# A change to a kernel

A Trainium2 kernel in raw Bass. Each change is traced through the code before it is run; then its result is given, and at the end why.

## The inputs

From the reference program:

~~~python
kernel_name = 'mk_decoder_postln_d2_seqx_r4_847a3f'
~~~

The reference program's inputs, by name, type and shape:

~~~text
x: float32 [16, 128, 512]
ctx_512: float32 [16, 128, 128]
L0_attn_wq: float32 [512, 512]
L0_attn_bq: float32 [512]
L0_attn_wk: float32 [128, 512]
L0_attn_bk: float32 [128]
L0_attn_wv: float32 [128, 512]
L0_attn_bv: float32 [128]
L0_attn_wo: float32 [512, 512]
L0_attn_bo: float32 [512]
L0_xattn_Wq: float32 [2048, 512]
L0_xattn_w_kc_q: float32 [16, 128, 384]
L0_xattn_w_kc_kv: float32 [16, 128, 128]
L0_xattn_W_qr: float32 [16, 384, 64]
L0_xattn_W_kr: float32 [16, 128, 64]
L0_xattn_Wo: float32 [512, 2048]
L0_ffn_w1: float32 [1408, 512]
L0_ffn_w2: float32 [1408, 512]
L0_ffn_w3: float32 [512, 1408]
L1_attn_Wqkv: float32 [512, 1536]
L1_attn_bqkv: float32 [1536]
L1_attn_Wout: float32 [512, 512]
L1_attn_bout: float32 [512]
L1_attn_slopes: float32 [16]
L1_xattn_Wq: float32 [512, 512]
L1_xattn_Wkv_expand: float32 [1024, 128]
L1_xattn_Wout: float32 [512, 512]
L1_ffn_gate_weight: float32 [8, 512]
L1_ffn_gate_up_weights: float32 [8, 704, 512]
L1_ffn_down_weights: float32 [8, 512, 352]
L1_ffn_shared_gate_up: float32 [1408, 512]
L1_ffn_shared_down: float32 [512, 704]
~~~

## The kernel

This version passes the check below. Parts that the changes do not touch are left out, as marked.

~~~python
import concourse.bass as bass
from concourse import mybir
from contextlib import ExitStack
F32 = mybir.dt.float32
F32R = mybir.dt.float32r
U32 = mybir.dt.uint32
ALU = mybir.AluOpType
ACT = mybir.ActivationFunctionType
AX = mybir.AxisListType.X
P = 128
B = 16
DM = 512
C = DM // P
GT = 4
G = B // GT
N = GT * P
H = 16
D = DM // H
KV = 4
XH = 16
XR = 64
# ... lines 22 to 24 left out
E = 8
SN = P
MOST = B * P // SN
TILES = (2 * B * P - E) // SN + E
SLOTS = TILES * SN
F1 = 352
NE = E + 2
FT = [128, 128, 96]
# ... lines 33 to 39 left out
class Transposer:
    def __init__(self, S, xth, xtl, sem, bank_of):
        self.S, self.xth, self.xtl, self.bank_of = S, xth, xtl, bank_of
        self.full, self.hi, self.lo = sem("xt_full"), sem("xt_hi"), sem("xt_lo")
    def on_pe(self, pe, t):
        S = self.S
        for c in range(C):
            m = pe.transpose(S.bank[self.bank_of(t)][:, c * P:(c + 1) * P], S.X[:, t, c * P:(c + 1) * P], S.ident[:, :])
        m.then_inc(self.full, 1)
    def on_act(self, act, t):
        act.wait_ge(self.full, t + 1)
        act.activation(self.xth[:, :, t * P:(t + 1) * P], four(self.S.bank[self.bank_of(t)]), ACT.Copy).then_inc(self.hi, 1)
    def on_dve(self, dve, t):
        dve.wait_ge(self.hi, t + 1)
        cols = slice(t * P, (t + 1) * P)
        dve.tensor_tensor(self.xtl[:, :, cols], four(self.S.bank[self.bank_of(t)]), f32(self.xth[:, :, cols]),
                          ALU.subtract).then_inc(self.lo, 1)
class Chain:
    def __init__(self, eng, sem):
        self.eng, self.sem, self.base, self.k = eng, sem, 0, 0
# ... lines 60 to 63 left out
    def link(self, ins):
        self.eng.wait_ge(self.sem, self.mark(ins))
# ... lines 66 to 69 left out
def products(pe, out, wh, wl, xh, xl, first, last, **kw):
    pe.matmul(out, wh, xh, start=first, stop=False, **kw)
    pe.matmul(out, wh, xl, start=False, stop=False, **kw)
    return pe.matmul(out, wl, xh, start=False, stop=last, **kw)
class Phase:
# ... lines 75 to 78 left out
    def sb(self, name, shape, dt=F32):
        return self.ctx.enter_context(self.nc.sbuf_tensor(f"{self.name}_{name}", shape, dt))
    def sem(self, name):
        self.sems.append(self.ctx.enter_context(self.nc.semaphore(f"{self.name}_{name}")))
        return self.sems[-1]
# ... lines 84 to 109 left out
def f32(ap):
    return ap.bitcast(F32)
def norm_stats(dve, ch, row, st, S):
    dve.tensor_copy(st.spare[:, 0:1], S.mhalf[:, :])
    ch.link(dve.bn_stats(out=st.six[:, :], in_=row))
    dve.tensor_copy(st.spare[:, 1:2], S.mhalf[:, :])
    ch.link(dve.bn_aggr(out=st.mv[:, :], in_=st.six[:, :]))
# ... lines 117 to 126 left out
        sb, sem = phase.sb, phase.sem
# ... lines 128 to 160 left out
            zeros = sb("zeros", [P, DM])
# ... lines 162 to 614 left out
def latent_phase(nc, S, w):
    T = XH // 2
# ... lines 617 to 620 left out
    with Phase(nc, "latent") as phase:
        sb, sem = phase.sb, phase.sem
# ... lines 623 to 657 left out
        first = heads(0)[1:] + folds(0, 1) + heads(0)[:1] + folds(2) + ks(0, 0, 1, 2, 3) + folds(3) + qs(0, 0) + folds(4, 5, 6, 7) + qs(0, 1)
# ... lines 659 to 863 left out
        def _(pe):
            for e in plan:
# ... lines 866 to 901 left out
                elif what == "k":
# ... lines 903 to 905 left out
                    for t in range(2):
                        cols = slice((2 * i + t) * P, (2 * i + t + 1) * P)
# ... lines 908 to 941 left out
                elif what in ("out0", "out1"):
# ... lines 943 to 948 left out
                    for j in range(4):
                        cols = slice(j * P, (j + 1) * P)
# ... lines 951 to 957 left out
def ternary_ffn_phase(nc, S, w):
    J = NF0
    with Phase(nc, "ternary") as phase:
        sb, sem = phase.sb, phase.sem
        xth, xtl = sb("xth", [P, C, B * P], F32R), sb("xtl", [P, C, B * P], F32R)
        RB = 3
        raw = sb("raw", [P, RB, 3, DM])
# ... lines 965 to 967 left out
        sg, hf = sb("sg", [P, 2, N]), sb("hf", [P, 2, N])
        hh, hl = sb("hh", [P, 2, N], F32R), sb("hl", [P, 2, N], F32R)
        st = [Stats(sb, i) for i in range(GT)]
        gate, up, yb = S.bank[0:2], S.bank[2:4], S.bank[4:8]
        raw_in = [sem(f"raw_in{b}") for b in range(RB)]
        summed, total, thr_done = sem("summed"), sem("total"), sem("thr_done")
        below_done, quant = sem("below_done"), sem("quant")
        gate_full, up_full, sig_done = sem("gate_full"), sem("up_full"), sem("sig_done")
        hf_done, hh_done, hl_done = sem("hf_done"), sem("hh_done"), sem("hl_done")
# ... lines 977 to 980 left out
        xt = Transposer(S, xth, xtl, sem, lambda t: t if t < 2 * GT else 2 + t % 2)
# ... lines 982 to 987 left out
        def _(sp):
# ... lines 989 to 993 left out
        def _(pool):
# ... lines 995 to 1008 left out
        def _(act):
            for t in range(GT):
                xt.on_act(act, t)
            def body(g, first):
                for j in range(J + 1):
# ... lines 1014 to 1021 left out
                    if j >= 1:
                        act.wait_ge(hf_done, g * J + j)
                        if j >= 3:
                            act.wait_ge(down_done, g * (J * GT) + (j - 2) * GT)
                        act.activation(hh[:, (j - 1) % 2, :], hf[:, (j - 1) % 2, :], ACT.Copy).then_inc(hh_done, 1)
            over_tokens(act, body)
        @block.vector
        def _(dve):
            ch = Chain(dve, dve_chain)
            dve.tensor_reduce(tot[:, :], S.tern_part[:, :].rearrange("p (g m) -> p m g", m=3), AX,
                              ALU.add).then_inc(summed, 1)
            dve.wait_ge(total, 1)
            for m in range(3):
                for s in range(2):
                    sign = 0.5 if s == 0 else -0.5
                    dve.tensor_scalar(thr[:, m, s:s + 1], yb[0][:, m:m + 1], sign / (F0 * DM), sign * 1e-8,
                                      ALU.mult, ALU.add).then_inc(thr_done, 1)
            dve.wait_ge(thr_done, 6)
            def compare(j):
                for m in range(3):
                    dve.wait_ge(below_done, 3 * j + m + 1)
                    dve.scalar_tensor_tensor(out=wq[:, j, m, :], in0=raw[:, j % RB, m, :], scalar=thr[:, m, 0:1],
                                             in1=below[:, m, :], op0=ALU.is_gt, op1=ALU.subtract).then_inc(quant, 1)
# ... lines 1045 to 1053 left out
            def body(g, first):
                if not first:
                    ch.turn(0, g - 1, 2 * GT)
                for j in range(J + 1):
# ... lines 1058 to 1062 left out
                    if j < J:
                        dve.wait_ge(sig_done, g * J + (j + 1))
                        dve.wait_ge(up_full, g * J + (j + 1))
                        if j >= 2:
                            dve.wait_ge(hh_done, g * J + (j - 1))
                        dve.tensor_tensor(hf[:, j % 2, :], sg[:, j % 2, :], up[j % 2][:, :], ALU.mult).then_inc(hf_done, 1)
                    if j >= 1:
                        q = (j - 1) % 2
                        dve.wait_ge(hh_done, g * J + j)
                        dve.tensor_tensor(hl[:, q, :], hf[:, q, :], f32(hh[:, q, :]), ALU.subtract).then_inc(hl_done, 1)
# ... lines 1073 to 1078 left out
                for i in range(GT):
                    row = S.X[:, g * GT + i, :]
                    dve.wait_ge(down_done, g * (J * GT) + ((J - 1) * GT + i + 1))
                    dve.tensor_tensor(row, row, yb[i][:, :], ALU.add).then_inc(y_free, 1)
# ... lines 1083 to 1090 left out
        def _(pe):
            pe.wait_ge(summed, 1)
            pe.matmul(yb[0][:, 0:3], S.ones_f[:, :], tot[:, :], start=True, stop=True).then_inc(total, 1)
            for t in range(GT):
                xt.on_pe(pe, t)
            pe.wait_ge(xt.lo, GT)
            pe.wait_ge(thr_done, 6)
            def body(g, first):
                toks = bass.ds(g * N, N)
                def ups(dst, m, j):
                    if first:
                        pe.wait_ge(quant, 3 * j + m + 1)
                    for c in range(C):
                        for n, x in enumerate((xth, xtl)):
                            a = pe.matmul(dst[:, :], wq[:, j, m, c * P:(c + 1) * P], x[:, c, toks],
                                          start=c == 0 and n == 0, stop=c == C - 1 and n == 1)
                    return a
                def down(j):
                    pe.wait_ge(hl_done, g * J + (j + 1))
# ... lines 1110 to 1116 left out
                for j in range(J):
                    if j >= 2:
                        pe.wait_ge(sig_done, g * J + (j - 1))
                    ups(gate[j % 2], 0, j).then_inc(gate_full, 1)
                    if j >= 2:
                        pe.wait_ge(hf_done, g * J + (j - 1))
                    if first:
                        for t in beside[j]:
                            xt.on_pe(pe, t)
                        if j == 2:
                            pe.wait_ge(xt.lo, 2 * GT)
                    if j >= 2:
                        down(j - 2)
                    if first and j >= 2 and beside[j]:
                        pe.wait_ge(xt.lo, beside[j][-1] + 1)
                    ups(up[j % 2], 1, j).then_inc(up_full, 1)
                down(J - 2)
                down(J - 1)
                if first:
                    pe.wait_ge(xt.lo, B)
# ... lines 1137 to 1146 stand in the diff
        xtl = sb("xtl", [P, C, B * P], F32R)
# ... lines 1148 to 1155 stand in the diff
        low, high = sb("low", [P, B]), sb("high", [P, B])
        mx, rec = sb("mx", [P, B]), sb("rec", [P, B])
        route = sb("route", [P, MOST + E * E + TILES])
        scratch = sb("scratch", [P, 3, P])
        before, past = scratch[:, 0, :], scratch[:, :, :].rearrange("p a n -> p (a n)")[:, 0:TILES * E].rearrange("p (i e) -> p i e", e=E)
        given, slot = (scratch[:, k, :].rearrange("p (t e) -> p t e", e=E) for k in (1, 2))
        count, tiles, start, end = (sb(n, [P, E]) for n in ("count", "tiles", "start", "end"))
        pairs = sb("pairs", [P, E, MOST])
        posf, owner = sb("posf", [P, 2, B]), sb("owner", [P, TILES])
        turns = sb("turns", [P, 2, TILES])
        gate, up, yb = S.bank[0:2], S.bank[2:4], S.bank[4:8]
# ... lines 1167 to 1173 stand in the diff
        hf_done, hh_done, hl_done = sem("hf_done"), sem("hh_done"), sem("hl_done")
# ... lines 1175 to 1186 stand in the diff
            else:
                with eng.Fori(0, G // 2) as m:
                    yield m
        def over_experts(eng, body):
            for s in range(2):
                body(s, s == 1)
        @block.sync
        def _(sp):
# ... lines 1195 to 1203 stand in the diff
            pool.wait_ge(slots_done, 1)
            for t in range(B):
                for k in range(2):
                    at = bass.IndirectOffsetOnAxis(ap=S.pos[:, k * B + t:k * B + t + 1], axis=0)
                    pool.indirect_dma_start(S.x_slots, at, S.X[:, t, :], None).then_inc(scattered, 16)
                if t % GT == GT - 1:
# ... lines 1210 to 1228 stand in the diff
                        if q >= 1:
# ... lines 1230 to 1263 stand in the diff
            rc.link(dve.tensor_reduce(mx[:, :], ex[:, :, :], AX, ALU.add))
            rc.link(dve.reciprocal(rec[:, :], mx[:, :]))
            rc.link(dve.tensor_tensor(ex[:, :, :], ex[:, :, :], b8(rec[:, :]), ALU.mult))
            for t in range(B):
                a = dve.max(out=m8[:, t, :], in_=ex[:, t, :])
            rc.link(a)
            for t in range(B):
                a = dve.max_index(ix[:, t, :], m8[:, t, :], ex[:, t, :])
            rc.link(a)
            rc.link(dve.tensor_copy(ixf[:, :, :], ix[:, :, :]))
            io = S.iota[:, :].unsqueeze(1).broadcast_to((P, B, E))
            for dst, op in ((low, ALU.min), (high, ALU.max)):
                a = dve.tensor_tensor(dst[:, :], ixf[:, :, 0], ixf[:, :, 1], op)
            rc.link(a)
            for dst, first in ((eq, low), (lg, high)):
                a = dve.tensor_tensor(dst[:, :, :], io, b8(first[:, :]), ALU.is_equal)
            rc.link(a)
            dve.tensor_scalar(before[:, :], S.dist[:, :], 0.0, None, ALU.is_gt)
            rc.link(dve.tensor_tensor(given[:, :, :], eq[:, :, :], lg[:, :, :], ALU.add))
            dve.tensor_reduce(count[:, :], given[:, :, :].rearrange("p t e -> p e t"), AX, ALU.add).then_inc(given_done, 1)
            weighed = (m8, given_ex)
            for dst, own in zip(weighed, (eq, lg)):
                a = dve.tensor_tensor(dst[:, :, :], ex[:, :, :], own[:, :, :], ALU.mult)
# ... lines 1287 to 1329 stand in the diff
                        if s == 0:
                            dve.wait_ge(scattered, m * (2 * 16 * 2 * GT) + (gg + 1) * 16 * 2 * GT)
                        for i in range(GT):
                            row = S.X[:, bass.ds(m * (2 * GT) + (gg * GT + i), 1), :].rearrange("p a n -> p (a n)")
                            dve.wait_ge(down_done, t * GT + GT * (2 * Q * s) + (gg * J * GT + (J - 1) * GT + i + 1))
# ... lines 1335 to 1382 stand in the diff
                for t in range(B - 1):
                    n = B - 1 - t
# ... lines 1385 to 1418 stand in the diff
                            if q == 2:
                                pe.wait_ge(slots_done, 1)
                                down(0)
                        if q >= 1 and not (s == 0 and m == 0 and q == 1):
                            down(q - 1)
                    down(Q - 1)
            over_experts(pe, body)
        blocks.close()
def expert_ffn_phase(nc, S, w):
    WU, WD = 2 * F1 * C, len(FT) * DM
    WE = WU + WD
    J = len(FT)
    HW = J * P
    PIECES = [slice(i * WE // 3, (i + 1) * WE // 3) for i in range(3)]
    NX = 4
    NY = 8
    sets = [(0, 4), (4, 8), (8, 12), (12, 14), (14, 16)]
    with Phase(nc, "expert") as phase:
        sb, sem = phase.sb, phase.sem
        raw = [S.raw, sb("raw", [P, WE])]
        weh, wel = S.weh, S.wel
# ... lines 1440 to 1442 left out
        sg, hf = sb("sg", [P, 2, F1]), sb("hf", [P, 2, F1])
# ... lines 1444 to 1448 left out
        gate, up, yb, tr, ht = S.bank[0:2], S.bank[2:4], S.bank[4:6], S.bank[6], S.bank[7]
        first_in = [sem(f"first_in{b}") for b in range(2)]
        raw_in = [sem(f"raw_in{b}") for b in range(2)]
# ... lines 1452 to 1454 left out
        w_hi, w_ready, tile_done, spare_set = sem("w_hi"), sem("w_ready"), sem("tile_done"), sem("spare_set")
        tr_full, tr_hi, tr_lo = sem("tr_full"), sem("tr_hi"), sem("tr_lo")
        gate_full, up_full, sig_done, hf_done = sem("gate_full"), sem("up_full"), sem("sig_done"), sem("hf_done")
# ... lines 1458 to 1466 left out
        def _(sp):
# ... lines 1468 to 1471 left out
            for e in (1, 2):
                sp.dma_start(raw[e % 2][:, :], w["experts"][e * P:(e + 1) * P, :]).then_inc(first_in[e % 2], 16)
# ... lines 1474 to 1484 left out
        def _(pool):
# ... lines 1486 to 1489 left out
            for e in range(1, E):
# ... lines 1491 to 1497 left out
                else:
                    pool.wait_ge(raw_in[b], 16 * ((e - 1) // 2))
                for p in range(3):
                    pool.tensor_copy(weh[:, e % 3, PIECES[p]], raw[b][:, PIECES[p]]).then_inc(w_hi, 1)
                for p in range(3):
                    pool.wait_ge(w_hi, 3 * (e - 1) + p + 1)
# ... lines 1504 to 1506 left out
                if e + 2 < E:
                    pool.wait_ge(w_ready, e + 1)
                    pool.dma_start(raw[b][:, :], w["experts"][(e + 2) * P:(e + 3) * P, :]).then_inc(raw_in[b], 16)
            def landed(e):
                at = pool.value_load(S.landed_at[0:1, e:e + 1], min_val=1, max_val=TILES + 2)
                pool.wait_ge(y_copied, at)
                pool.tensor_tensor(out=spare[:, e - E + 6:e - E + 7], in0=spare[:, 0:1], in1=spare[:, 0:1], op=ALU.add)
            def gather(n):
                at = bass.IndirectOffsetOnAxis(ap=S.pos[:, n:n + 1], axis=0)
                pool.indirect_dma_start(yg[:, n % NY, :], None, S.y_slots, at).then_inc(yg_in[n % NY], 16)
            def norm(k):
                lo, hi = sets[k]
# ... lines 1519 to 1539 left out
        def _(act):
# ... lines 1541 to 1574 left out
        def _(dve):
# ... lines 1576 to 1593 left out
            def low(t):
# ... lines 1595 to 1599 left out
            def high(t):
# ... lines 1601 to 1604 left out
            def spread(k):
                lo, hi = sets[k]
                dve.wait_ge(mv_done, hi)
                dve.tensor_scalar(ve[:, lo:hi], mv[:, lo:hi, 1], EPS, None, ALU.add).then_inc(ve_done, 1)
            def shifts(k):
                lo, hi = sets[k]
# ... lines 1611 to 1631 left out
        def _(pe):
            def owner(i):
                ring = pe.value_load(S.ring[0:1, i:i + 1], min_val=0, max_val=2)
# ... lines 1635 to 1645 left out
            def ups(dst, i, ring, col):
                for c in range(C):
                    at = c * 2 * F1 + col
                    m = products(pe, dst[:, 0:F1], xgh[:, i % 2, c, :], xgl[:, i % 2, c, :],
                                 moving(weh, ring, at, F1), moving(wel, ring, at, F1), c == 0, c == C - 1)
                return m
            def down(i, ring):
# ... lines 1653 to 1655 left out
                for j in range(J):
                    r, cols = FT[j], slice(j * P, (j + 1) * P)
# ... lines 1658 to 1663 left out
            for i in range(TILES):
                ring, order = rings[i]
                pe.wait_ge(w_ready, order)
                pe.wait_ge(tr_lo, i + 1)
                if i >= 2:
                    pe.wait_ge(sig_done, i - 1)
                ups(gate[i % 2], i, ring, 0).then_inc(gate_full, 1)
                if i >= 2:
                    pe.wait_ge(hf_done, i - 1)
                ups(up[i % 2], i, ring, F1).then_inc(up_full, 1)
# ... lines 1674 to 1678 left out
                pe.wait_ge(hf_done, i + 1)
# ... lines 1680 to 1686 left out
def build(nc, a, out, phases=6):
    with ExitStack() as ctx:
        S = Shared()
        def sb(n, shape, dt=F32):
            return ctx.enter_context(nc.sbuf_tensor(n, shape, dt))
        S.psum = ctx.enter_context(nc.psum_tensor("banks", [P, 8, N], F32))
        S.bank = [S.psum[:, i, :] for i in range(8)]
        S.X = sb("X", [P, B, DM])
        S.ident, S.ones_f = sb("ident", [P, P]), sb("ones_f", [P, P])
        S.mhalf, S.iota = sb("mhalf", [P, 1]), sb("iota", [P, E])
        S.tern_part = sb("tern_part", [P, 3 * G])
        S.dist = sb("dist", [P, P])
        S.x_dram = a[""]["x"].rearrange("b p n -> p b n")
        S.ctx_dram = a[""]["ctx"].rearrange("b p n -> p b n")
        S.out_dram = out.rearrange("b p n -> p b n")
        S.x_slots, S.y_slots = (nc.dram_tensor(n, (SLOTS, DM), F32).ap() for n in ("x_slots", "y_slots"))
        S.pos, S.free_at = sb("pos", [P, 2 * B], U32), sb("free_at", [P, E], U32)
        S.landed_at = sb("landed_at", [P, E], U32)
        S.ring, S.owner1 = sb("ring", [P, TILES], U32), sb("owner1", [P, TILES], U32)
        S.score = sb("score", [P, 2 * B])
        S.ternary = a["ternary"]["w"]
        S.rope_rows, S.rope_cols, S.kv_rope = a[""]["rope_rows"], a[""]["rope_cols"], a[""]["kv_rope"]
        masks = ctx.enter_context(ExitStack())
        S.tril, S.upper, S.causal = (masks.enter_context(nc.sbuf_tensor(n, [P, P], F32)) for n in ("tril", "upper", "causal"))
        loaded, S.ones_set = ctx.enter_context(nc.semaphore("tables_in")), ctx.enter_context(nc.semaphore("ones_set"))
        tables = [(S.ident, a[""]["ident"]), (S.tril, a[""]["tril"]), (S.upper, a[""]["upper"]), (S.causal, a[""]["causal"]), (S.dist, a[""]["dist"]), (S.iota, a[""]["iota"])]
        with nc.Block() as block:
            @block.sync
            def _(sp):
                for dst, src in tables:
                    sp.dma_start(dst[:, :], src).then_inc(loaded, 16)
                sp.wait_ge(loaded, 16 * len(tables))
            @block.vector
            def _(dve):
# ... lines 1721 to 1733 left out
        if phases >= 6:
            masks.close()
            WE = 2 * F1 * C + len(FT) * DM
            S.raw = sb("weights_raw", [P, WE])
            weights = sb("weights", [P, 3, 2, WE], F32R)
# ... lines 1739 to 1742 left out
        else:
            with nc.Block() as block:
                dbg = ctx.enter_context(nc.semaphore("dbg"))
                @block.sync
                def _(sp):
                    sp.dma_start(S.out_dram, S.X[:, :, :]).then_inc(dbg, 16)
                    sp.wait_ge(dbg, 16)
def layouts(i):
    import numpy as np
    def lay(t):
        return np.ascontiguousarray(t.reshape(-1, P, t.shape[1]).transpose(1, 0, 2))
    def rows(t):
        return np.ascontiguousarray(np.broadcast_to(t.reshape(1, -1), (P, t.size)))
    def cols(*ts):
# ... lines 1757 to 1763 left out
          "attn0.o": lay(turn(i["L0_attn_wo"].T)), "attn0.bqk": cols(bq, bk), "attn0.bqk_swapped": cols(swap(bq), swap(bk)),
          "attn0.bv": rows(i["L0_attn_bv"]), "attn0.bo": rows(i["L0_attn_bo"])}
    w = i["L1_attn_Wqkv"]
    b = i["L1_attn_bqkv"]
    o |= {"attn1.q": lay(w[:, :DM]), "attn1.k": lay(w[:, DM:2 * DM]), "attn1.v": lay(w[:, 2 * DM:]),
          "attn1.o": lay(i["L1_attn_Wout"]), "attn1.bqk": cols(b[:2 * DM]), "attn1.bv": rows(b[2 * DM:]),
          "attn1.bo": rows(i["L1_attn_bout"]), "attn1.slopes": rows(i["L1_attn_slopes"])}
    w = i["L1_xattn_Wkv_expand"].T
    o |= {"cross1.q": lay(i["L1_xattn_Wq"].T), "cross1.k": lay(w[:, :DM]), "cross1.v": lay(w[:, DM:]),
          "cross1.o": lay(i["L1_xattn_Wout"].T)}
    o["latent.fold"] = np.concatenate([
        i["L0_xattn_Wq"].reshape(XH, P, DM),
        i["L0_xattn_w_kc_q"].reshape(XH, P, 3, P).transpose(0, 3, 2, 1).reshape(XH, P, 3 * P),
        i["L0_xattn_W_qr"].reshape(XH, 3, P, XR).transpose(0, 2, 1, 3).reshape(XH, P, 3 * XR),
        i["L0_xattn_w_kc_kv"],
        i["L0_xattn_Wo"].T.reshape(XH, P, DM)], 2)
    o["latent.kr"] = np.ascontiguousarray(i["L0_xattn_W_kr"].transpose(1, 0, 2)).reshape(P, -1)
# ... lines 1781 to 1795 stand in the diff
    f = np.float32
    t = np.arange(P)
    inv = (1.0 / f(10000.0) ** (np.arange(0, D, 2, dtype=f) / f(D))).astype(f)
    def rope(pos, inv, repeat):
        fr = pos[:, None].astype(f) * inv[None, :]
        e = np.repeat(fr, 2, -1) if repeat else np.concatenate([fr, fr], -1)
        sn = np.sin(e)
        sn[:, :e.shape[1] // 2] *= -1
        return np.stack([np.cos(e), sn])
    r = rope(np.arange(H), inv, False)
    q = r.reshape(2, KV, H // KV, D).transpose(0, 2, 1, 3).reshape(2, DM)
    qk = np.concatenate([q, r[:, :KV].reshape(2, P)], 1)
    cols = np.concatenate([qk.reshape(2, 5, P), np.zeros((2, 3, P), f)], 1).transpose(2, 0, 1)
    invk = (1.0 / f(10000.0) ** (np.arange(0, P, 2, dtype=f) / f(P))).astype(f)
    d = t[:, None] - t[None, :]
    earlier = np.arange(E)[:, None] > np.arange(E)[None, :]
    route = np.tile(np.concatenate([np.arange(MOST) * SN, earlier.reshape(-1), np.arange(TILES)]), (P, 1))
    o = {"expert.route": route, "ident": np.eye(P), "tril": np.where(d >= 0, 1.0, 0.0), "upper": np.where(d <= 0, 1.0, 0.0),
         "causal": np.where(d >= 0, 0.0, -1e38), "dist": np.maximum(-d, 0), "iota": np.tile(np.arange(E), (P, 1)),
# ... lines 1815 to 1817 left out
def kernel(**inputs):
# ... lines 1819 to 1824 left out
    for name, v in arrays.items():
        group, _, key = name.rpartition(".")
        a[group][key] = nc.dram_tensor("in_" + name.replace(".", "_"), v.shape, F32, kind="ExternalInput").ap()
# ... lines 1828 to 1831 left out
~~~

## The check

Each version is built for the chip and then run in the instruction-level simulator with its race detector on. The run must end, and the outputs must be finite and agree with the reference within bounds. A version can fail by a data race, a semaphore race, a deadlock, NaN or inf, wrong values, a read of memory that it has not written, or a refusal by the build. The simulator fills memory that was never written with NaN and refuses most reads of bytes that still belong to an earlier tile. The race detector takes semaphore waits and drains, with what follows from them, as order. Queue order serves between TensorE's matmuls and transposes, except in the row-tile case below; on another engine it does not order a compute instruction's write after an earlier compute instruction's read, whatever the distance. It also counts as data races, when nothing orders them, two engines on one PSUM bank and 32-partition quadrant, reads included; two matmuls from different row tiles of one tiling mode into one bank and quadrant; and two Pool instructions in which different Q7 cores both read or both write the same 16 partitions, the cores being counted from each operand's start partition. A wait on an engine's compute instruction covers its earlier compute instructions. Most reads of SBUF or PSUM bytes last written under another tensor's name are refused, padding included.

## Change 1, to the kernel above

~~~diff
--- before.py
+++ after.py
@@ -1137,10 +1137,15 @@
             over_tokens(pe, body)
         blocks.close()
 def shared_ffn_phase(nc, S, w):
-    WU, WD = 2 * F1 * C, len(FT) * DM
-    WE = WU + WD
-    J = len(FT)
+    WE = 2 * F1 * C + len(FT) * DM
+    J = 3
     Q = 2 * J
+    EXTRA = DM // 2
+    WIDE = [2 * J * P, 2 * (J - 1) * P + P]
+    UP_AT, DOWN_AT = [0, EXTRA], [C * WIDE[0], EXTRA + C * WIDE[1]]
+    CUT = [c * WIDE[0] for c in range(C + 1)] + [WE]
+    CUT1 = [0, EXTRA] + [EXTRA + k * (WE - EXTRA) // 3 for k in range(1, 4)]
+    A_DONE, B_DONE = len(CUT) - 1, len(CUT) + len(CUT1) - 2
     with Phase(nc, "shared") as phase:
         sb, sem = phase.sb, phase.sem
         xth = S.ring3[:, 0:C * B * P].rearrange("p (c n) -> p c n", c=C)
@@ -1148,8 +1153,7 @@
         raw, weh, wel = S.raw, S.weh, S.wel
         sg, hf = sb("sg", [P, 2, N]), sb("hf", [P, 2, N])
         hh, hl = sb("hh", [P, 2, N], F32R), sb("hl", [P, 2, N], F32R)
-        gw = sb("gw", [P, C, E])
-        gwh, gwl = (t[:, 0, 0:C * P].rearrange("p (c n) -> p c n", c=C) for t in (hh, hl))
+        gw = hf[:, 1, 0:C * D].rearrange("p (c e) -> p c e", c=C)
         lg, ex, m8, eq = (sb(n, [P, B, E]) for n in ("lg", "ex", "m8", "eq"))
         ix, ixf = sb("ix", [P, B, E], U32), sb("ixf", [P, B, E])
         given_ex = ixf
@@ -1167,7 +1171,7 @@
         raw_in, w_hi, w_lo = sem("raw_in"), sem("w_hi"), sem("w_lo")
         route_in, given_done, ranked = sem("route_in"), sem("given_done"), sem("ranked")
         slots_done, rows_done, scattered = sem("slots_done"), sem("rows_done"), sem("scattered")
-        gw_in, gw_zero, gw_hi, gw_lo = sem("gw_in"), sem("gw_zero"), sem("gw_hi"), sem("gw_lo")
+        gw_in = sem("gw_in")
         rt_full, rt_copied, lg_full = sem("rt_full"), sem("rt_copied"), sem("lg_full")
         diff_done, ex_done, router_chain = sem("diff_done"), sem("ex_done"), sem("router_chain")
         gate_full, up_full, sig_done = sem("gate_full"), sem("up_full"), sem("sig_done")
@@ -1175,12 +1179,23 @@
         down_done, y_free = sem("down_done"), sem("y_free")
         blocks = ExitStack()
         block = blocks.enter_context(nc.Block())
-        xt = Transposer(S, xth, xtl, sem, lambda t: t % 8)
-        CUT = [k * WE // G for k in range(G + 1)]
-        def up_w(t, s, c, col, width):
-            return t[:, s, c * 2 * F1 + col:c * 2 * F1 + col + width]
+        xt = Transposer(S, xth, xtl, sem, lambda t: t % 7)
+        def mixed(s, q):
+            return s == 1 and q % J == J - 1
+        def rows_of(s, q):
+            return slice(P // 2, P) if mixed(s, q) else slice(0, P)
+        def up_w(t, s, c, col):
+            at = UP_AT[s] + c * WIDE[s] + col
+            return t[:, s, at:at + P]
         def down_w(t, s, j):
-            return t[0:FT[j], s, WU + j * DM:WU + (j + 1) * DM]
+            at = DOWN_AT[s] + j * DM
+            if (s, j) == (0, J - 1):
+                return [(0, t[:, 0, at:WE]), (EXTRA, t[:, 1, 0:EXTRA])]
+            return [(0, t[rows_of(s, j), s, at:at + DM])]
+        def ups_done(s, m, q):
+            if s == 0:
+                return m * Q + q + 1
+            return m * 2 * (J - 1) + (2 * Q + (q // J) * (J - 1) + q % J + 1)
         def halves(eng, s):
             if s == 0:
                 yield from range(G // 2)
@@ -1195,9 +1210,9 @@
             sp.dma_start(gw[:, :, :], w["router"]).then_inc(gw_in, 16)
             sp.dma_start(route[:, :], w["route"]).then_inc(route_in, 16)
             sp.dma_start(raw[:, :], w["experts"][E * P:(E + 1) * P, :]).then_inc(raw_in, 16)
-            sp.wait_ge(w_lo, 1)
+            sp.wait_ge(w_lo, A_DONE)
             sp.dma_start(raw[:, :], w["experts"][(E + 1) * P:(E + 2) * P, :]).then_inc(raw_in, 16)
-            sp.wait_ge(w_lo, 2)
+            sp.wait_ge(w_lo, B_DONE)
             sp.dma_start(raw[:, :], w["experts"][0:P, :]).then_inc(raw_in, 16)
         @block.gpsimd
         def _(pool):
@@ -1210,19 +1225,18 @@
                     pool.wait_ge(scattered, 16 * 2 * (t + 1))
         @block.scalar
         def _(act):
-            act.wait_ge(gw_in, 16)
-            act.wait_ge(gw_zero, 2)
-            act.activation(gwh[:, :, 0:E], gw[:, :, :], ACT.Copy).then_inc(gw_hi, 1)
             for t in range(B):
                 xt.on_act(act, t)
             act.wait_ge(raw_in, 16)
-            act.activation(weh[:, 0, :], raw[:, :], ACT.Copy).then_inc(w_hi, 1)
+            for a, z in zip(CUT, CUT[1:]):
+                act.activation(weh[:, 0, a:z], raw[:, a:z], ACT.Copy).then_inc(w_hi, 1)
             act.wait_ge(diff_done, 1)
             act.activation(ex[:, :, :], lg[:, :, :], ACT.Exp).then_inc(ex_done, 1)
             def body(s, last):
-                act.wait_ge(raw_in, 32 + 16 * s)
-                act.wait_ge(gate_full, 2 * Q * s + 1)
-                act.activation(weh[:, 1 - s, :], raw[:, :], ACT.Copy).then_inc(w_hi, 1)
+                if s == 1:
+                    act.wait_ge(raw_in, 48)
+                    act.wait_ge(gate_full, 2 * Q + 1)
+                    act.activation(weh[:, 0, :], raw[:, :], ACT.Copy).then_inc(w_hi, 1)
                 for m in halves(act, s):
                     t = m * Q
                     for q in range(Q + 1):
@@ -1230,34 +1244,38 @@
                             act.wait_ge(hf_done, t + (2 * Q * s + q))
                             if q >= 3:
                                 act.wait_ge(down_done, t * GT + GT * (2 * Q * s + q - 2))
-                            b, r = (q - 1) % 2, FT[(q - 1) % J]
-                            act.activation(hh[0:r, b, :], hf[0:r, b, :], ACT.Copy).then_inc(hh_done, 1)
+                            b, r = (q - 1) % 2, rows_of(s, q - 1)
+                            act.activation(hh[r, b, :], hf[r, b, :], ACT.Copy).then_inc(hh_done, 1)
                         if q < Q:
                             act.wait_ge(gate_full, t + (2 * Q * s + q + 1))
                             if q >= 2:
                                 act.wait_ge(hf_done, t + (2 * Q * s + q - 1))
-                            r = FT[q % J]
-                            act.activation(sg[0:r, q % 2, :], gate[q % 2][0:r, :], ACT.Silu).then_inc(sig_done, 1)
+                            n = P // 2 if mixed(s, q) else P
+                            act.activation(sg[rows_of(s, q), q % 2, :], gate[q % 2][0:n, :], ACT.Silu).then_inc(sig_done, 1)
+                        k = q - 2
+                        if s == 0 and m == 0 and 0 <= k < len(CUT1) - 1:
+                            act.wait_ge(raw_in, 32)
+                            act.activation(weh[:, 1, CUT1[k]:CUT1[k + 1]], raw[:, CUT1[k]:CUT1[k + 1]], ACT.Copy).then_inc(w_hi, 1)
             over_experts(act, body)
         @block.vector
         def _(dve):
             rc = Chain(dve, router_chain)
-            for t in (gwh, gwl):
-                dve.memset(f32(t), 0.0).then_inc(gw_zero, 1)
-            dve.wait_ge(gw_hi, 1)
-            dve.tensor_tensor(gwl[:, :, 0:E], gw[:, :, :], f32(gwh[:, :, 0:E]), ALU.subtract).then_inc(gw_lo, 1)
             for t in range(B):
                 xt.on_dve(dve, t)
-            for g in range(G):
-                dve.wait_ge(rt_full, g + 1)
-                dve.tensor_copy(sg[0:E, g % 2, :], gate[g % 2][0:E, :]).then_inc(rt_copied, 1)
-                dve.wait_ge(w_hi, 1)
-                a = dve.tensor_tensor(wel[:, 0, CUT[g]:CUT[g + 1]], raw[:, CUT[g]:CUT[g + 1]],
-                                      f32(weh[:, 0, CUT[g]:CUT[g + 1]]), ALU.subtract)
-            a.then_inc(w_lo, 1)
+            def low_part(s, cuts, k, done):
+                dve.wait_ge(w_hi, done + k + 1)
+                a, z = cuts[k], cuts[k + 1]
+                dve.tensor_tensor(wel[:, s, a:z], raw[:, a:z], f32(weh[:, s, a:z]), ALU.subtract).then_inc(w_lo, 1)
+            for k in range(2):
+                low_part(0, CUT, k, 0)
+            dve.wait_ge(rt_full, 2)
+            dve.tensor_copy(sg[:, 0, :], yb[3]).then_inc(rt_copied, 1)
+            for k in range(2, C):
+                low_part(0, CUT, k, 0)
             dve.wait_ge(lg_full, 1)
             b8 = lambda t: t.unsqueeze(2).broadcast_to((P, B, E))
-            rc.link(dve.tensor_copy(lg[:, :, :], yb[-1][:, 0:B * E].rearrange("p (t e) -> p t e", e=E)))
+            by_tile = yb[2].rearrange("p (i g e) -> p g i e", i=GT, e=D)[:, :, :, 0:E]
+            rc.link(dve.tensor_copy(lg[:, :, :].rearrange("p (g i) e -> p g i e", i=GT), by_tile))
             rc.link(dve.tensor_reduce(mx[:, :], lg[:, :, :], AX, ALU.max))
             dve.tensor_tensor(lg[:, :, :], lg[:, :, :], b8(mx[:, :]), ALU.subtract).then_inc(diff_done, 1)
             dve.wait_ge(ex_done, 1)
@@ -1287,43 +1305,46 @@
             rc.link(a)
             for k, dst in enumerate(weighed):
                 dve.tensor_reduce(S.score[:, k * B:(k + 1) * B], dst[:, :, :], AX, ALU.add)
-            dve.wait_ge(route_in, 16)
-            steps = route[:, 0:MOST].unsqueeze(1).broadcast_to((P, E, MOST))
-            earlier = route[:, MOST:MOST + E * E].rearrange("p (a b) -> p a b", b=E)
-            tile_ids = route[:, MOST + E * E:MOST + E * E + TILES]
-            dve.wait_ge(ranked, 1)
-            rc.link(dve.tensor_copy(end[:, :], yb[1][:, 0:E]))
-            rc.link(dve.tensor_tensor(pairs[:, :, :], end[:, :].unsqueeze(2).broadcast_to((P, E, MOST)), steps, ALU.is_gt))
-            rc.link(dve.tensor_reduce(tiles[:, :], pairs[:, :, :], AX, ALU.add))
-            rc.link(dve.tensor_tensor(pairs[:, :, 0:E], earlier, tiles[:, :].unsqueeze(1).broadcast_to((P, E, E)), ALU.mult))
-            rc.link(dve.tensor_reduce(start[:, :], pairs[:, :, 0:E], AX, ALU.add))
-            rc.link(dve.scalar_tensor_tensor(out=slot[:, :, :], in0=start[:, :].unsqueeze(1).broadcast_to((P, B, E)),
-                                             scalar=float(SN), in1=yb[0][:, 0:B * E].rearrange("p (t e) -> p t e", e=E),
-                                             op0=ALU.mult, op1=ALU.add))
-            for k, own in ((0, eq), (1, lg)):
-                a = dve.tensor_tensor(own[:, :, :], own[:, :, :], slot[:, :, :], ALU.mult)
-            rc.link(a)
-            for k, own in ((0, eq), (1, lg)):
-                a = dve.tensor_reduce(posf[:, k, :], own[:, :, :], AX, ALU.add)
-            rc.link(a)
-            dve.tensor_copy(S.pos[:, :], posf[:, :, :].rearrange("p k t -> p (k t)")).then_inc(slots_done, 1)
-            rc.link(dve.tensor_tensor(end[:, :], start[:, :], tiles[:, :], ALU.add))
-            rc.link(dve.tensor_tensor(past[:, :, :], tile_ids.unsqueeze(2).broadcast_to((P, TILES, E)),
-                                      end[:, :].unsqueeze(1).broadcast_to((P, TILES, E)), ALU.is_ge))
-            rc.link(dve.tensor_reduce(owner[:, :], past[:, :, :], AX, ALU.add))
-            rc.link(dve.tensor_scalar(owner[:, :], owner[:, :], E - 1.0, None, ALU.min))
-            for k in range(2):
-                a = dve.tensor_scalar(turns[:, k, :], owner[:, :], 3.0 * k + 3.0, -3.0, ALU.is_ge, ALU.mult)
-            rc.link(a)
-            rc.link(dve.tensor_tensor(turns[:, 0, :], turns[:, 0, :], turns[:, 1, :], ALU.add))
-            dve.tensor_tensor(S.ring[:, :], owner[:, :], turns[:, 0, :], ALU.add).then_inc(rows_done, 1)
-            dve.tensor_scalar(S.owner1[:, :], owner[:, :], 1.0, None, ALU.add).then_inc(rows_done, 1)
-            dve.tensor_scalar(S.free_at[:, :], end[:, :], 1.0, None, ALU.add).then_inc(rows_done, 1)
-            dve.tensor_scalar(S.landed_at[:, :], end[:, :], 2.0, None, ALU.add).then_inc(rows_done, 1)
-            dve.wait_ge(rows_done, 4)
+            low_part(0, CUT, C, 0)
+            def positions():
+                dve.wait_ge(route_in, 16)
+                steps = route[:, 0:MOST].unsqueeze(1).broadcast_to((P, E, MOST))
+                earlier = route[:, MOST:MOST + E * E].rearrange("p (a b) -> p a b", b=E)
+                dve.wait_ge(ranked, 1)
+                rc.link(dve.tensor_copy(end[:, :], yb[1][:, 0:E]))
+                rc.link(dve.tensor_tensor(pairs[:, :, :], end[:, :].unsqueeze(2).broadcast_to((P, E, MOST)), steps, ALU.is_gt))
+                rc.link(dve.tensor_reduce(tiles[:, :], pairs[:, :, :], AX, ALU.add))
+                rc.link(dve.tensor_tensor(pairs[:, :, 0:E], earlier, tiles[:, :].unsqueeze(1).broadcast_to((P, E, E)), ALU.mult))
+                rc.link(dve.tensor_reduce(start[:, :], pairs[:, :, 0:E], AX, ALU.add))
+                rc.link(dve.scalar_tensor_tensor(out=slot[:, :, :], in0=start[:, :].unsqueeze(1).broadcast_to((P, B, E)),
+                                                 scalar=float(SN), in1=yb[0][:, 0:B * E].rearrange("p (t e) -> p t e", e=E),
+                                                 op0=ALU.mult, op1=ALU.add))
+                for k, own in ((0, eq), (1, lg)):
+                    a = dve.tensor_tensor(own[:, :, :], own[:, :, :], slot[:, :, :], ALU.mult)
+                rc.link(a)
+                for k, own in ((0, eq), (1, lg)):
+                    a = dve.tensor_reduce(posf[:, k, :], own[:, :, :], AX, ALU.add)
+                rc.link(a)
+                dve.tensor_copy(S.pos[:, :], posf[:, :, :].rearrange("p k t -> p (k t)")).then_inc(slots_done, 1)
+            def owners():
+                rc.link(dve.tensor_tensor(end[:, :], start[:, :], tiles[:, :], ALU.add))
+                tile_ids = route[:, MOST + E * E:MOST + E * E + TILES]
+                rc.link(dve.tensor_tensor(past[:, :, :], tile_ids.unsqueeze(2).broadcast_to((P, TILES, E)),
+                                          end[:, :].unsqueeze(1).broadcast_to((P, TILES, E)), ALU.is_ge))
+                rc.link(dve.tensor_reduce(owner[:, :], past[:, :, :], AX, ALU.add))
+                rc.link(dve.tensor_scalar(owner[:, :], owner[:, :], E - 1.0, None, ALU.min))
+                for k in range(2):
+                    a = dve.tensor_scalar(turns[:, k, :], owner[:, :], 3.0 * k + 3.0, -3.0, ALU.is_ge, ALU.mult)
+                rc.link(a)
+                rc.link(dve.tensor_tensor(turns[:, 0, :], turns[:, 0, :], turns[:, 1, :], ALU.add))
+                dve.tensor_tensor(S.ring[:, :], owner[:, :], turns[:, 0, :], ALU.add).then_inc(rows_done, 1)
+                dve.tensor_scalar(S.owner1[:, :], owner[:, :], 1.0, None, ALU.add).then_inc(rows_done, 1)
+                dve.tensor_scalar(S.free_at[:, :], end[:, :], 1.0, None, ALU.add).then_inc(rows_done, 1)
+                dve.tensor_scalar(S.landed_at[:, :], end[:, :], 2.0, None, ALU.add).then_inc(rows_done, 1)
+                dve.wait_ge(rows_done, 4)
             def body(s, last):
-                dve.wait_ge(w_hi, s + 2)
-                dve.tensor_tensor(wel[:, 1 - s, :], raw[:, :], f32(weh[:, 1 - s, :]), ALU.subtract).then_inc(w_lo, 1)
+                if s == 1:
+                    low_part(0, [0, WE], 0, B_DONE)
                 for m in halves(dve, s):
                     t = m * Q
                     def sums(gg):
@@ -1335,48 +1356,54 @@
                             dve.tensor_tensor(row, row, yb[i][:, :], ALU.add).then_inc(y_free, 1)
                     for q in range(Q + 1):
                         if q >= 1:
-                            b, r = (q - 1) % 2, FT[(q - 1) % J]
+                            b, r = (q - 1) % 2, rows_of(s, q - 1)
                             dve.wait_ge(hh_done, t + (2 * Q * s + q))
-                            dve.tensor_tensor(hl[0:r, b, :], hf[0:r, b, :], f32(hh[0:r, b, :]),
-                                              ALU.subtract).then_inc(hl_done, 1)
+                            dve.tensor_tensor(hl[r, b, :], hf[r, b, :], f32(hh[r, b, :]), ALU.subtract).then_inc(hl_done, 1)
+                        if s == 0 and m == 0 and q == 2:
+                            positions()
                         if q == J + 1:
                             sums(0)
                         if q < Q:
-                            r = FT[q % J]
+                            r = rows_of(s, q)
                             dve.wait_ge(sig_done, t + (2 * Q * s + q + 1))
-                            dve.wait_ge(up_full, t + (2 * Q * s + q + 1))
+                            if mixed(s, q):
+                                dve.wait_ge(gate_full, t + (2 * Q * s + q + 1))
+                            else:
+                                dve.wait_ge(up_full, ups_done(s, m, q))
                             if q >= 2:
                                 dve.wait_ge(hh_done, t + (2 * Q * s + q - 1))
-                            dve.tensor_tensor(hf[0:r, q % 2, :], sg[0:r, q % 2, :], up[q % 2][0:r, :],
-                                              ALU.mult).then_inc(hf_done, 1)
+                            risen = (gate if mixed(s, q) else up)[q % 2]
+                            dve.tensor_tensor(hf[r, q % 2, :], sg[r, q % 2, :], risen[r, :], ALU.mult).then_inc(hf_done, 1)
+                        if s == 0 and m == 0 and q == 3:
+                            owners()
+                        if s == 0 and m == 0 and 2 <= q < len(CUT1) + 1:
+                            low_part(1, CUT1, q - 2, A_DONE)
                         if q == Q:
                             sums(1)
             over_experts(dve, body)
         @block.tensor
         def _(pe):
-            def router_rows(g):
-                pe.wait_ge(rt_copied, g + 1)
+            def logits(groups):
+                for c in range(C):
+                    for k, half in enumerate((xth, xtl)):
+                        for g in groups:
+                            m = pe.matmul(yb[3][D * g:D * g + D, :], gw[:, c, :], f32(half[:, c, g * N:(g + 1) * N]),
+                                          start=c == 0 and k == 0, stop=c == C - 1 and k == 1)
+                m.then_inc(rt_full, 1)
+            def router_rows():
+                pe.wait_ge(rt_copied, 1)
                 for i in range(GT):
-                    t = g * GT + i
-                    m = pe.transpose(yb[-1][:, t * E:(t + 1) * E], sg[0:E, g % 2, i * P:(i + 1) * P], S.ident[0:E, 0:E])
-                return m
+                    m = pe.transpose(yb[2][:, i * P:(i + 1) * P], sg[:, 0, i * P:(i + 1) * P], S.ident[:, :])
+                m.then_inc(lg_full, 1)
             for t in range(B):
-                if t >= 8:
-                    pe.wait_ge(xt.lo, t - 7)
+                if t >= 7:
+                    pe.wait_ge(xt.lo, t - 6)
                 xt.on_pe(pe, t)
+                if t == 11:
+                    pe.wait_ge(gw_in, 16)
+                    logits((0, 1))
             pe.wait_ge(xt.lo, B)
-            pe.wait_ge(gw_lo, 1)
-            for g in range(G):
-                if g >= 2:
-                    pe.wait_ge(rt_copied, g - 1)
-                cols = slice(g * N, (g + 1) * N)
-                for c in range(C):
-                    m = products(pe, gate[g % 2][:, :], gwh[:, c, :], gwl[:, c, :], xth[:, c, cols], xtl[:, c, cols],
-                                 c == 0, c == C - 1)
-                m.then_inc(rt_full, 1)
-                if g >= 1:
-                    router_rows(g - 1)
-            router_rows(G - 1).then_inc(lg_full, 1)
+            logits((2, 3))
             def ranks():
                 pe.wait_ge(given_done, 1)
                 pe.matmul(yb[0][:, 0:B * E], before[:, :], given[:, :, :].rearrange("p t e -> p (t e)"), start=True, stop=False)
@@ -1385,34 +1412,47 @@
                     pe.matmul(yb[0][:, (t + 1) * E:B * E].rearrange("p (t e) -> p t e", e=E), S.ones_f[:, :],
                               given[:, t:t + 1, :].broadcast_to((P, n, E)), start=False, stop=t == B - 2)
                 pe.matmul(yb[1][:, 0:E], S.ones_f[:, :], count[:, :], start=True, stop=True).then_inc(ranked, 1)
-            def ups(dst, s, col, r, toks):
+            def ups(dst, s, col, toks, first=False):
                 for c in range(C):
-                    m = products(pe, dst[0:r, :], up_w(weh, s, c, col, r), up_w(wel, s, c, col, r),
+                    if first:
+                        pe.wait_ge(w_lo, c + 1)
+                    m = products(pe, dst, up_w(weh, s, c, col), up_w(wel, s, c, col),
                                  xth[:, c, toks], xtl[:, c, toks], c == 0, c == C - 1)
                 return m
             def body(s, last):
                 for m in halves(pe, s):
-                    pe.wait_ge(w_lo, s + 1)
+                    if s == 1:
+                        pe.wait_ge(w_lo, B_DONE)
                     t = m * Q
                     def down(q):
-                        j, r = q % J, FT[q % J]
+                        j, r = q % J, rows_of(s, q)
                         pe.wait_ge(hl_done, t + (2 * Q * s + q + 1))
+                        if s == 0 and m == 0 and q in (0, J - 1):
+                            pe.wait_ge(w_lo, A_DONE if q == 0 else A_DONE + 1)
                         if j == 0 and q:
                             pe.wait_ge(y_free, m * (2 * GT) + (B * s + (q // J) * GT))
                         for i in range(GT):
                             cols = slice(i * P, (i + 1) * P)
-                            ins = products(pe, yb[i][:, :], hh[0:r, q % 2, cols], hl[0:r, q % 2, cols],
-                                           down_w(weh, s, j), down_w(wel, s, j), j == 0, j == J - 1)
+                            for (at, high), (_, low) in zip(down_w(weh, s, j), down_w(wel, s, j)):
+                                ins = products(pe, yb[i][:, at:at + high.shape[1]], hh[r, q % 2, cols], hl[r, q % 2, cols],
+                                               high, low, j == 0, j == J - 1)
                             ins.then_inc(down_done, 1)
                     for q in range(Q):
                         j = q % J
                         toks = bass.ds(m * (2 * N) + (q // J) * N, N)
                         if q >= 2:
                             pe.wait_ge(sig_done, t + (2 * Q * s + q - 1))
-                        ups(gate[q % 2], s, j * P, FT[j], toks).then_inc(gate_full, 1)
-                        if q >= 2:
-                            pe.wait_ge(hf_done, t + (2 * Q * s + q - 1))
-                        ups(up[q % 2], s, F1 + j * P, FT[j], toks).then_inc(up_full, 1)
+                            if mixed(s, q - 2):
+                                pe.wait_ge(hf_done, t + (2 * Q * s + q - 1))
+                        if mixed(s, q):
+                            ups(gate[q % 2], s, 2 * (J - 1) * P, toks).then_inc(gate_full, 1)
+                        else:
+                            ups(gate[q % 2], s, j * P, toks, s == 0 and m == 0 and q == 0).then_inc(gate_full, 1)
+                            if s == 0 and m == 0 and q == 0:
+                                router_rows()
+                            if q >= 2:
+                                pe.wait_ge(hf_done, t + (2 * Q * s + q - 1))
+                            ups(up[q % 2], s, (J - s) * P + j * P, toks).then_inc(up_full, 1)
                         if s == 0 and m == 0:
                             if q == 1:
                                 ranks()
@@ -1781,15 +1821,21 @@
     up = [lay(i[f"L0_ffn_{k}"].T).reshape(P, C, NF0, P).transpose(0, 2, 1, 3).reshape(P, NF0, DM) for k in ("w1", "w2")]
     o["ternary.w"] = np.stack(up + [lay(i["L0_ffn_w3"].T)], 2)
     gu, dn = i["L1_ffn_gate_up_weights"], i["L1_ffn_down_weights"]
-    sg, sd = i["L1_ffn_shared_gate_up"].reshape(2, 2, F1, DM), i["L1_ffn_shared_down"].reshape(DM, 2, F1)
     ex = []
-    for e in range(NE):
-        u = gu[e] if e < E else sg[:, e - E].reshape(2 * F1, DM)
-        d = (dn[e] if e < E else sd[:, e - E]).T
+    for e in range(E):
+        d = dn[e].T
         d = np.concatenate([d, np.zeros((len(FT) * P - F1, DM), d.dtype)])
-        ex.append(np.concatenate([lay(u.T).reshape(P, -1), lay(d).reshape(P, -1)], 1))
+        ex.append(np.concatenate([lay(gu[e].T).reshape(P, -1), lay(d).reshape(P, -1)], 1))
+    g, u = (lay(t.T) for t in i["L1_ffn_shared_gate_up"].reshape(2, 2 * F1, DM))
+    d = i["L1_ffn_shared_down"].T
+    d = np.concatenate([d[:5 * P], np.zeros((P // 2, DM), d.dtype), d[5 * P:]])
+    d = lay(d).reshape(P, -1)
+    n, z, m = 3 * P, 5 * P, 2 * DM + DM // 2
+    ex.append(np.concatenate([np.concatenate([g[:, :, :n], u[:, :, :n]], 2).reshape(P, -1), d[:, :m]], 1))
+    ex.append(np.concatenate([d[:, m:3 * DM], np.concatenate([g[:, :, n:z], u[:, :, n:z], g[:, :, z:], u[:, :, z:]], 2).reshape(P, -1),
+                              d[:, 3 * DM:]], 1))
     o["expert.experts"] = np.concatenate(ex)
-    o["expert.router"] = lay(i["L1_ffn_gate_weight"].T)
+    o["expert.router"] = np.pad(lay(i["L1_ffn_gate_weight"].T), ((0, 0), (0, 0), (0, D - E)))
     return {k: np.ascontiguousarray(v) for k, v in o.items()}
 def tables():
     import numpy as np
~~~

### Trace

1. The diff in order.
   - Constants: `WIDE`, `UP_AT`, `DOWN_AT`, `CUT` (6 entries), `CUT1` (5 entries), `A_DONE` = 5, `B_DONE` = 9.
   - `gw` becomes a view of `hf[:, 1, 0:128]`; `gwh`, `gwl` and three semaphores go.
   - `Transposer` uses bank `t % 7`; new helpers `mixed`, `rows_of`, `ups_done`; `up_w` and `down_w` are rewritten.
   - sync: the raw reloads wait for `w_lo` 5 and 9.
   - scalar: `weh[:, 0]` in five pieces, `weh[:, 1]` in four pieces during q = 2..5.
   - vector: `low_part`, one copy of bank 7 into `sg[:, 0]`, `positions()` at q = 2, `owners()` at q = 3.
   - tensor: `logits` into `yb[3]` in four column groups, one of them inside the transpose loop; `router_rows` after the first gate; a mixed tile for s = 1.
   - Host layouts: shared weights packed anew, router padded to 32 columns.

2. `gw` storage. Its bytes are `hf[:, 1, 0:128]`, filled by the DMA behind `gw_in`. The first DVE write of `hf[:, 1, :]` is at q = 1 and waits for `sig_done` 2, which follows `gate_full` 2, which PE raises after both `logits` calls in its program order. The name is `hf` throughout, so no other tensor owns the bytes, and PE waits for `gw_in` 16 before its first read. Closed.

3. Banks of the transposer. `t % 7` gives 0..6, so bank 7 (`yb[3]`) is free for `logits`. Tile t reuses the bank of t-7, whose last reader is DVE's subtract, which raises `xt.lo` to t-6. The guard `if t >= 7: pe.wait_ge(xt.lo, t - 6)` gives 1 at t = 7, 5 at t = 11 and 9 at t = 15. The bank reuse is ordered.

4. Does `logits((0, 1))` at t = 11 find its inputs written? N = GT*P = 512. Group 0 reads columns 0..511, tiles 0..3; group 1 reads `half[:, c, 512:1024]`, tiles 4..7, from both `xth` and `xtl`. DVE writes tile k of `xtl` and raises `xt.lo` to k+1; ACT writes tile k of `xth` and raises `xt.hi` to k+1. Group 1 therefore needs `xt.lo` at 8. The waits PE has passed are `xt.lo` 1, 2, 3, 4 and, at t = 11, 5. The line between is `pe.wait_ge(gw_in, 16)`, a count from the router DMA, which the sync queue issues with no tie to DVE. `xt.lo` 5 covers tiles 0..4 only. Tiles 5, 6 and 7 of `xtl`, columns 640..1023, have no ordered writer before the read.

5. Could something else order it? PE's own transposes of tiles 5..7 precede the matmuls, but they are the producers of PSUM, not of `xtl`. ACT's tile 5 waits for `xt.full` 6 and DVE's tile 5 waits for `xt.hi` 6, both running after PE and with nothing returned to PE until `xt.lo` 6, awaited at t = 12, after `logits`. The value 8 is awaited first at t = 14. For `xth`, DVE's wait on `hi` carries order through `lo` 5, again only to tile 4. The architecture page of the Trainium skill has engines running in parallel and synchronised only through semaphores. So PE reads of tiles 5..7 and the ACT and DVE writes are unordered whatever the timing.

6. `logits((2, 3))` follows `pe.wait_ge(xt.lo, B)`, so all 16 tiles are in. The four groups use output partitions 0, 32, 64, 96 of one bank. The PSUM page of the Trainium skill makes the zero region bank × written quadrant, so each group's start flag leaves the others' bits alone. `rt_full` reaches 2 only after both calls. Closed.

7. `router_rows` reads `sg[:, 0, :]` after PE raised `gate_full` to 1. May ACT's Silu overwrite it? Before `body`, ACT has `act.wait_ge(diff_done, 1)`. `diff_done` follows DVE's `lg_full` wait, and `lg_full` is raised by the last router transpose. Closed. The target `yb[2]`, bank 6, was last read for tile 13, covered by `xt.lo` 16.

8. Weight pieces. PE's first gate waits `w_lo` c+1 for 1..4, and `CUT` splits at each c*768. DVE raises 1, 2 before waiting for `rt_full`, 3, 4 after, and 5 after the routing work; `down(0)` waits for 5. Given ranks at q = 1 of PE and `given_done` raised earlier by DVE, no cycle shows. Second set: ACT at q = 2..5 raises `w_hi` 6..9, DVE follows to `w_lo` 9; `down(2)` waits for 6, available at DVE's q = 2. For s = 1, ACT waits for `gate_full` 13, after the last `down` of s = 0, then `w_hi` 10 releases DVE. Counts agree.

9. `positions` reads banks 4 and 5 before raising `slots_done`; `down(0)` waits for it at q = 2. `ex`/`lg` reuse is ordered by `diff_done` and `ex_done` against ACT's Exp and by links on DVE. The mixed tile computes gate in rows 0..63 and up in 64..127; `sg` and `gate` both enter the multiply at partition 64, and the half-row down matmuls use K = 64 against K = 128 elsewhere, a different tiling mode. PE waits for `hf_done` before reusing that gate bank.

10. Weighing. Steps 2, 3, 6, 7, 8 and 9 close. Step 4 stays open: the early `logits((0, 1))` reads three tiles whose writers PE has not waited for. It occurs on every schedule as an unordered pair, early in the phase; stale or NaN data would be only its consequence. The forecast is a data race between PE's reads of `xth`/`xtl` and the ACT/DVE writes of tiles 5 to 7.

Verdict before the run: it fails with a data race (chance of passing: 4 in 100).

### Result

The version failed with a data race.

~~~text
RaceCondition: Single-core race (core 0)
READ(weights) without proper synchronization with prior op WRITE(weights) which is Activation instruction #1266, but this READ is only synchronized with Activation instructions through #1265.
Prior Instruction I-14981 : ACT Activation wait:S[shared_xt_full]>=6 out=[dt.float32r@weights_set+18048:[[26112, 128], [2048, 4], [1, 128]]] in=[dt.float32@banks_set+2560:[[4096, 128], [1, 512]], 0, 1, 0] func=ActivationFunctionType.Copy  update:S[shared_xt_hi]++1
Current Instruction I-15633 :  PE Matmult out=[dt.float32@banks_set+134656:[[4096, 32], [1, 512]]] in=[dt.float32@weights_set+17920:[[26112, 128], [1, 512]], dt.float32@shared_hf_set+512:[[1024, 128], [1, 32]]] start_tensor_calc=True stop_tensor_calc=False tile_size=(128, 32) tile_position=(0, 32) 
~~~

## Why change 1 failed

Another version passed the same check. Against the failing version (the hunks that bear on the fault; 5 others are left out):

~~~diff
--- before.py
+++ after.py
@@ -1401,9 +1401,13 @@
                 xt.on_pe(pe, t)
                 if t == 11:
                     pe.wait_ge(gw_in, 16)
+                    pe.wait_ge(xt.lo, 8)
+                    pe.wait_ge(gw_zero, 1)
+                    pe.matmul(yb[3], scratch[:, 0, :], S.ident[:, 0:1].broadcast_to((P, N)), start=True, stop=False)
                     logits((0, 1))
             pe.wait_ge(xt.lo, B)
             logits((2, 3))
+            pe.matmul(yb[3][:, 0:1], scratch[:, 0, :], S.ident[:, 0:1], start=False, stop=True).then_inc(rt_full, 1)
             def ranks():
                 pe.wait_ge(given_done, 1)
                 pe.matmul(yb[0][:, 0:B * E], before[:, :], given[:, :, :].rearrange("p t e -> p (t e)"), start=True, stop=False)
~~~

The rule, from the checker's message and the architecture page of the Trainium skill, is that a read on one engine of bytes written by another needs a semaphore wait that covers the write. `logits((0, 1))` runs at `t == 11`. For g = 1 it reads `half[:, c, 512:1024]`, tiles 4 to 7. The last `pe.wait_ge(xt.lo, t - 6)` asks for 5, which covers tiles 0 to 4, and `gw_in` adds nothing for these tiles.

The message names this pair. I-14981 is ACT's copy for tile 5: it waits for `shared_xt_full` 6, reads the bank at offset 2560 = 5 × 512 and writes from 18048. I-15633 is the matmul at `tile_position=(0, 32)`, reading 512 elements from 17920, so tile 5 begins 128 elements in. PE is synchronised only through Activation #1265, one short of #1266.

In the passing version `pe.wait_ge(xt.lo, 8)` stands before `logits((0, 1))`. DVE reaches 8 only after its tile 7 subtract, which waited for `xt.hi` 8, so both halves are written. This wait is the cure. The opening zero matmul in the same hunk orders none of these writes; what raises `gw_zero` is not printed, and the wait for 8 suffices without it.

A chip is exposed too: its engines run in parallel, and nothing holds the matmul back until tiles 5 to 7 are copied, so the router may read stale bytes. No chip run is shown.

The trace in hindsight. The forecast was right. Step 4 decided it, with the count of `xt.lo` 5 against the needed 8, and step 5 excluded another ordering path; the message confirms tile 5 of `xth` on ACT.

Step 1 is false in "four column groups, one of them inside the transpose loop": one call stands there, but `logits((0, 1))` covers two groups.

The other recounted values hold: `xt.lo` 6 first awaited at t = 12 and 8 at t = 14, five and four weight pieces, `w_lo` 5 and 9, `w_hi` 10, `gate_full` 13. The result settles only the doubt of step 4; the closures in steps 6 to 9 lie past the reported stop, and this failing run does not test them.

To carry over. When a consumer of several tiles is moved into the loop that produces them, compare the highest tile it reads with the semaphore value awaited by then; a wait written for bank reuse may lag by the number of banks.
